# A change to a kernel

A Trainium2 kernel in raw Bass. Each change is traced through the code before it is run; then its result is given, and at the end why.

## The inputs

From the reference program:

~~~python
kernel_name = 'mk_decoder_preln_d1_seqx_r4_3ad1a2'
~~~

The reference program's inputs, by name, type and shape:

~~~text
x: float32 [4, 1024, 256]
ctx_1024: float32 [4, 77, 256]
mask_BxSxS2_ik1: int32 [4, 1024, 77]
L0_attn_Wq: float32 [256, 256]
L0_attn_bq: float32 [256]
L0_attn_Wk: float32 [256, 64]
L0_attn_bk: float32 [64]
L0_attn_Wv: float32 [256, 64]
L0_attn_bv: float32 [64]
L0_attn_Wo: float32 [256, 256]
L0_attn_bo: float32 [256]
L0_xattn_Wq: float32 [16, 256, 64]
L0_xattn_Wk: float32 [16, 256, 64]
L0_xattn_Wv: float32 [16, 256, 64]
L0_xattn_Wo: float32 [1024, 256]
L0_ffn_ln_scale: float32 [256]
L0_ffn_ln_bias: float32 [256]
L0_ffn_gate_w: float32 [8, 256]
L0_ffn_Wg: float32 [8, 256, 512]
L0_ffn_Wu: float32 [8, 256, 512]
L0_ffn_Wd: float32 [8, 512, 256]
L0_ffn_sWg: float32 [256, 512]
L0_ffn_sWu: float32 [256, 512]
L0_ffn_sWd: float32 [512, 256]
~~~

## The kernel

This version passes the check below. Parts that the changes do not touch are left out, as marked.

~~~python
import math
import concourse.bass as bass
from concourse import mybir
from contextlib import ExitStack
F32 = mybir.dt.float32
F32R = mybir.dt.float32r
BF16 = mybir.dt.bfloat16
I32 = mybir.dt.int32
U32 = mybir.dt.uint32
ALU = mybir.AluOpType
ACT = mybir.ActivationFunctionType
AX = mybir.AxisListType
P = 128
# ... lines 14 to 18 left out
NT = B * TB
# ... lines 20 to 45 left out
def at(i, per, plus):
    return i * per + plus
def peeled(i, below):
    return isinstance(i, int) and i < below
# ... lines 50 to 60 left out
def load_group(eng, T, i, slot):
    g, b, e = i // B, i % B, slot % 2
    KS, QS = T["KS"].bitcast(F32), T["QS"].bitcast(F32)
    for r in range(2):
        top = r * ROWS
        eng.dma_start(KS[top:top + 2 * HD, slot, :],
                      T["k_parts"][b, 0:1, g, :, :].to_broadcast([2, HD, S])).then_inc(T["loaded"][e], 16)
# ... lines 68 to 72 left out
def phase_qkv(nc, T):
    X, ident, VA, q_parts, k_parts = T["X"], T["ident"], T["VA"], T["q_parts"], T["k_parts"]
    with ExitStack() as ctx:
        def sb(name, shape, dt=F32):
            return ctx.enter_context(nc.sbuf_tensor(name, shape, dt))
        def sem(name):
            return ctx.enter_context(nc.semaphore(name))
# ... lines 80 to 145 left out
        def _(pool):
# ... lines 147 to 149 left out
            pool.affine_select(out=ident[:, :], in_=ident[:, :], compare_op=ALU.not_equal, fill=1.0,
# ... lines 151 to 163 left out
        def _(dve):
            def step(quad):
# ... lines 166 to 188 left out
                if t := quad(0):
                    i, e = t
                    if not peeled(i, 2):
                        dve.wait_ge(xn_done, at(i, QUAD, -QUAD))
                        dve.sem_inc(T["waited_dve"], 1)
                    dve.wait_ge(stats_done, at(i, QUAD, QUAD))
                    dve.sem_inc(T["waited_dve"], 1)
# ... lines 196 to 206 left out
        def _(act):
# ... lines 208 to 213 left out
            act.activation(VA[:, :, :, :].rearrange("p g t v -> p (g t v)"), ident[:, 0:1].to_broadcast([P, NG * TB * VW]),
                           ACT.Copy, scale=0.0).then_inc(va_set, 1)
            act.wait_ge(va_set, 1)
            act.activation(VA[:, :, :, HD:HD + 1].rearrange("p g t v -> p (g t) v"),
                           ident[:, 0:1].rearrange("p (a v) -> p a v", a=1).to_broadcast([P, NG * TB, 1]),
# ... lines 219 to 295 left out
def phase_attention(nc, T):
    VA, OU, QS, KS, m_parts = T["VA"], T["OU"], T["QS"], T["KS"], T["m_parts"]
    loaded = T["loaded"]
    with ExitStack() as ctx:
        def sb(name, shape, dt=F32):
            return ctx.enter_context(nc.sbuf_tensor(name, shape, dt))
        def sem(name):
            return ctx.enter_context(nc.semaphore(name))
# ... lines 304 to 325 left out
        exp_done = sem("exp_done")
# ... lines 327 to 362 left out
        def _(pool):
# ... lines 364 to 367 left out
            def values(i, e):
                if not (isinstance(i, int) and i < 2):
                    pool.wait_ge(pv_done, count(i, NC, -NC))
                    pool.sem_inc(T["waited_pool"], 1)
                pool.tensor_copy(VG[:, e, :, :], VA[:, i, :, :]).then_inc(v_copied, 1)
            def maxima(g):
                pool.wait_ge(v_copied, g // 2 + 1)
                pool.wait_ge(neg_done, g + 1)
                if g:
                    pool.wait_ge(mt_done, g)
                    pool.sem_inc(T["waited_pool"], 1)
# ... lines 379 to 415 left out
        def _(act):
# ... lines 417 to 420 left out
            def exps(i):
                for u in range(NU):
                    k, a = divmod(u, 2)
                    act.wait_ge(b_done, count(i, NU, u + 1))
                    if a == 0 and (k >= 4 or not (isinstance(i, int) and i < 1)):
                        act.wait_ge(pv_done, count(i, NC, k - 3))
                    act.activation(PT[:, k % 4, 2 * a:2 * a + 2, :].rearrange("p h n -> p (h n)"),
                                   psB[:, u % 2, :, :].rearrange("p a n -> p (a n)"), ACT.Exp, scale=SCALE).then_inc(exp_done, 1)
                    if u == LAG - 2 and not (isinstance(i, int) and i < 1):
                        take_out(count(i, 1, -1), 1)
                    if u == NC + LAG - 2:
                        take_out(i, 0)
            for i in range(NG):
                exps(i)
            take_out(NG - 1, 1)
        @block.tensor
        def _(pe):
            def pass_a(i, slot, v, r):
                h, t, n = unit_a(v, r)
                m, top = 2 * v + r, r * ROWS
                if not (isinstance(i, int) and i == 0 and m < RING):
                    pe.wait_ge(max_taken, count(i, 2 * NU, bank_free(slot, m)))
                pe.matmul(psA[:, bank_of(slot, m), :], QS[top:top + KQ, slot, h // 2, t * P:(t + 1) * P],
                          KS[top:top + KQ, slot, n * HALF:(n + 1) * HALF], start=True, stop=True).then_inc(a_done, 1)
            def pass_b(i, slot, u, r, first):
                k, a = divmod(u, 2)
                half, c = divmod(k, TB)
                top = r * ROWS
                if first and not (isinstance(i, int) and i == 0 and u < 2):
                    pe.wait_ge(exp_done, count(i, NU, u - 1))
                mm = pe.matmul(psB[:, u % 2, r, :], KS[top:top + KM, slot, c * P:(c + 1) * P],
                               QS[top:top + KM, slot, a, half * HALF:(half + 1) * HALF], start=True, stop=True)
                if not first:
                    mm.then_inc(b_done, 1)
            def times_values(i, e, w):
                k, q = divmod(w, 2)
                half, c = divmod(k, TB)
                cols = slice(q * HALF // 2, (q + 1) * HALF // 2)
                if q == 0:
                    pe.wait_ge(exp_done, count(i, NU, 2 * k + 2))
                if c == 0 and q == 0:
                    if half == 0:
                        pe.wait_ge(v_copied, count(i, 1, 1))
                    if half or not (isinstance(i, int) and i < 1):
                        pe.wait_ge(out_copied, count(i, 2, half))
                for h in range(GH):
                    mm = pe.matmul(psO[h * VW:(h + 1) * VW, 0, cols], VG[:, e, c, :], PT[:, k % 4, h, cols],
                                   start=(c == 0 and q == 0), stop=(c == TB - 1 and q == 1))
                if q == 1:
                    mm.then_inc(pv_done, 1)
            def group(i, slot):
                e = slot % 2
                for u in range(NU):
                    if u % NC == 0:
                        pe.wait_ge(rows_set[u // NC], NROWS * (i + 1))
                    ahead = 0 if u < NU - NC - LEAD else 1
                    has_a = i + ahead < NG
                    if u == NU - NC - LEAD and has_a:
                        pe.wait_ge(loaded[1 - e], NLOAD * ((i + 1) // 2 + 1))
                    for r in range(2):
                        if has_a:
                            pass_a(i + ahead, (slot + ahead) % SLOTS, (u + NC + LEAD) % NU, r)
                        pass_b(i, slot, u, 1 - r, r == 0)
                    if u >= LAG:
                        times_values(i, e, u - LAG)
                    elif i:
                        times_values(i - 1, 1 - e, u - LAG + NU)
            pe.wait_ge(loaded[0], NLOAD)
            for v in range(NC + LEAD):
                for r in range(2):
                    pass_a(0, 0, v, r)
            for i in range(NG):
                group(i, i % SLOTS)
            for u in range(NU, NU + LAG):
                times_values(NG - 1, 1, u - LAG)
EARLY_TILES = 24
XH = 16
XD = 64
SC = 77
XW = XH * XD
NPR = XH // 2
NPK = -(-XH * SC // P)
CX = B * SC
SBANKS = [(0, 6), (6, 6), (12, 4)]
XSCALE = XD ** -0.5
NEG = -1e10
NEG_RAW = NEG / XSCALE
def phase_self_out(nc, T):
    X, OU, ident = T["X"], T["OU"], T["ident"]
    with ExitStack() as ctx:
        def sb(name, shape, dt=F32):
            return ctx.enter_context(nc.sbuf_tensor(name, shape, dt))
        def sem(name):
            return ctx.enter_context(nc.semaphore(name))
        wo = sb("wo_sb", [P, KD, D])
        bo = sb("bo_sb", [P, D])
        OT = sb("OT", [P, 2, NKV, P])
        recip = sb("recip", [P, 2, NH])
        ON = sb("ON", [P, 2, D])
        ONT = sb("ONT", [P, 2, KD, P])
        assert nc.sbuf_base <= T["context_from"]
        psR = ctx.enter_context(nc.psum_tensor("psR", [P, 2, HALF], F32))
        psU = ctx.enter_context(nc.psum_tensor("psU", [P, 2, HALF], F32))
        psY = ctx.enter_context(nc.psum_tensor("psY", [P, 2, HALF], F32))
        w_in = sem("so_w_in")
        bias_added = sem("so_bias_added")
        sums_in = [sem("so_sums_in_even"), sem("so_sums_in_odd")]
        rows_done = sem("so_rows_done")
        recip_done = sem("so_recip_done")
        norm_done = sem("so_norm_done")
        turned = sem("so_turned")
        turned_in = sem("so_turned_in")
        y_done = sem("so_y_done")
        x_added = sem("so_x_added")
        block = ctx.enter_context(nc.Block())
        @block.sync
        def _(sp):
            sp.dma_start(wo[:, :, :], T["Wo"].rearrange("(k p) n -> p k n", p=P)).then_inc(w_in, 16)
            sp.dma_start(bo[:, :], T["bo"].rearrange("(a n) -> a n", a=1).to_broadcast([P, D])).then_inc(w_in, 16)
            def load(i, e):
                if not peeled(i, 2):
                    sp.wait_ge(rows_done, at(i, 1, -1))
                sp.dma_start(OT[:, e, :, :], OU[:, :, bass.ds(i * P, P)]).then_inc(sums_in[e], 16)
            load(0, 0)
            load(1, 1)
            with sp.Fori(1, NT // 2) as j:
                load(j * 2, 0)
                load(j * 2 + 1, 1)
            for e in range(2):
                sp.wait_ge(sums_in[e], 16 * (NT // 2))
        @block.gpsimd
        def _(pool):
            pool.wait_ge(w_in, 32)
            with pool.Fori(0, NT) as i:
                pool.tensor_tensor(X[:, i, :], X[:, i, :], bo[:, :], ALU.add).then_inc(bias_added, 1)
                pool.wait_ge(bias_added, at(i, 1, 1))
        @block.tensor
        def _(pe):
            pe.wait_ge(w_in, 32)
            def step(tile):
                if t := tile(2):
                    i, e = t
                    pe.wait_ge(turned_in, at(i, 1, 1))
                    if not peeled(i, 2):
                        pe.wait_ge(x_added, at(i, 1, -1))
                    for k in range(KD):
                        mm = pe.matmul(psY[:, e, 0:D], ONT[:, e, k, :], wo[:, k, :], start=(k == 0), stop=(k == KD - 1))
                    mm.then_inc(y_done, 1)
                if t := tile(1):
                    i, e = t
                    pe.wait_ge(norm_done, at(i, 1, 1))
                    if not peeled(i, 2):
                        pe.wait_ge(turned_in, at(i, 1, -1))
                    for k in range(KD):
                        mm = pe.transpose(psU[:, e, k * P:(k + 1) * P], ON[:, e, k * P:(k + 1) * P], ident[:, :])
                    mm.then_inc(turned, 1)
                if t := tile(0):
                    i, e = t
                    pe.wait_ge(sums_in[e], at(i - e, 8, 16))
                    if not peeled(i, 2):
                        pe.wait_ge(norm_done, at(i, 1, -1))
                    for g in range(NKV):
                        mm = pe.transpose(psR[:, e, g * P:(g + 1) * P], OT[:, e, g, :], ident[:, :])
                    mm.then_inc(rows_done, 1)
            staggered(pe, NT, (0, 1, 2), step)
        @block.vector
        def _(dve):
            def step(tile):
                if t := tile(0):
                    i, e = t
# ... lines 591 to 597 left out
                    dve.tensor_tensor(ON[:, e, :].rearrange("p (h d) -> p h d", d=HD), rows[:, :, 0:HD],
                                      recip[:, e, :].rearrange("p (h a) -> p h a", a=1).to_broadcast([P, NH, HD]),
# ... lines 600 to 617 left out
def context_places(nc, T):
    sizes = {"cx_keys": [P, NPR, CX], "cx_rows": [SC, B, D], "cx_turned": [P, KD, CX], "cx_wk": [P, KD, XW], "cx_wq": [P, NPR, D],
# ... lines 620 to 622 left out
    for name, shape in sizes.items():
        T[name] = nc.alloc_sbuf_tensor_at(name, shape, F32, offset=offset)
        offset += 4 * math.prod(shape[1:])
        if name == "cx_wv":
            assert offset >= T["context_from"] + 4 * B * KD * NPK * P
# ... lines 628 to 637 left out
def phase_context(nc, T):
    ident, VO, mx_kept, mx_in = T["ident"], T["VO"], T["mx_kept"], T["mx_in"]
    KX, cx, cxT, wk, wq, wv, wo, VX, VT = (T[f"cx_{n}"] for n in ("keys", "rows", "turned", "wk", "wq", "wv", "wo", "values", "products"))
    with ExitStack() as ctx:
        def sem(name):
            return ctx.enter_context(nc.semaphore(name))
        MA = T["MX"] = nc.alloc_sbuf_tensor_at("cx_mx", [P, B, 2, KD, XH * SC], F32R, offset=T["place"]["MX_place"])
        assert nc.sbuf_base <= T["context_from"] and T["place"]["VO"] == T["place"]["MX_place"] + 4 * 2 * 2 * KD * XH * SC
# ... lines 646 to 658 left out
        def pair_columns(ap, r):
            return ap[:, :, 2 * r * SC:(2 * r + 2) * SC].rearrange("p b (h n) -> p h b n", h=2)
# ... lines 661 to 672 left out
        def _(pool):
            pool.wait_ge(m_done, UNITS)
            pool.wait_ge(v_done, NPR)
            pool.memset(VT[:, :, :, XH * SC:], 0.0).then_inc(padded, 1)
        @block.tensor
        def _(pe):
# ... lines 679 to 693 left out
            for b in range(B):
                for k in range(KD):
                    mm = pe.transpose(psP[:, k, b * SC:(b + 1) * SC], cx[:, b, k * P:(k + 1) * P], ident[0:SC, 0:SC])
# ... lines 697 to 712 left out
                    pe.wait_ge(k_in, NPR)
                scores(KD * r + 1)
            for u in range(UNITS):
                if u < 3:
                    pe.wait_ge(low_in, UNITS - 2 + u)
                else:
                    pe.wait_ge(p_in[(u - 3) % 2], (u - 3) // 2 + 1)
                if u % KD == 0:
                    pe.wait_ge(v_in, u // KD + 1)
                by_heads(u + UNITS, wo, VX, p_done)
            for engine in p_in:
                pe.wait_ge(engine, UNITS // 2)
            pe.wait_ge(padded, 1)
            for n in range(BACK):
                b, pair = divmod(n, NPK // 2)
                if n >= BACK_RING:
                    pe.wait_ge(r_in[n % 2], (n - BACK_RING) // 2 + 1)
                for half in range(2):
                    for k in range(KD):
                        mm = pe.transpose(bank_back(n)[:, half * D + k * P:half * D + (k + 1) * P],
                                          VT[:, b, k, (2 * pair + half) * P:(2 * pair + half + 1) * P], ident[:, :])
                mm.then_inc(r_done, 1)
        def back(n):
            b, pair = divmod(n, NPK // 2)
            return VO[:, b, 2 * pair:2 * pair + 2, :], bank_back(n).rearrange("p (c n) -> p c n", n=D)
        @block.vector
        def _(dve):
            def low(u):
                r, k = divmod(u, KD)
                dve.wait_ge(high_in, u + 1)
                dve.tensor_tensor(pair_columns(MA[:, :, 1, k, :], r), pair_banks(u), pair_columns(MA[:, :, 0, k, :], r),
                                  ALU.subtract).then_inc(low_in, 1)
            for r in range(NPR):
                low(KD * r)
                dve.wait_ge(v_done, r + 1)
                dve.tensor_copy(VX[:, r, :], psP[:, r % 2, 0:CX]).then_inc(v_in, 1)
                low(KD * r + 1)
            dve.wait_ge(m_done, UNITS)
            for u in range(1, UNITS, 2):
                dve.wait_ge(p_done, u + 1)
                dve.tensor_copy(pair_columns(VT[:, :, u % KD, :], u // KD), pair_banks(u + UNITS)).then_inc(p_in[1], 1)
            dve.wait_ge(mx_in, 64)
            for n in range(1, BACK, 2):
                dve.wait_ge(r_done, n + 1)
                to, source = back(n)
                dve.tensor_copy(to, source).then_inc(r_in[1], 1)
        @block.scalar
        def _(act):
            act.wait_ge(turned, 1)
            act.activation(cxT[:, :, :], psP[:, :, 0:CX], ACT.Copy).then_inc(turned_in, 1)
            for r in range(NPR):
                act.wait_ge(k_done, r + 1)
                act.activation(KX[:, r, :], psP[:, r % 2, 0:CX], ACT.Copy).then_inc(k_in, 1)
            for u in range(UNITS):
                r, k = divmod(u, KD)
                act.wait_ge(m_done, u + 1)
                act.activation(pair_columns(MA[:, :, 0, k, :], r), pair_banks(u), ACT.Copy).then_inc(high_in, 1)
            act.wait_ge(v_done, NPR)
            for u in range(0, UNITS, 2):
                act.wait_ge(p_done, u + 1)
                act.activation(pair_columns(VT[:, :, u % KD, :], u // KD), pair_banks(u + UNITS), ACT.Copy).then_inc(p_in[0], 1)
            act.wait_ge(mx_in, 64)
            for n in range(0, BACK, 2):
                act.wait_ge(r_done, n + 1)
                to, source = back(n)
                act.activation(to, source, ACT.Copy).then_inc(r_in[0], 1)
def phase_cross(nc, T):
    X, XF, LG, ident, MX, VO = T["X"], T["XF"], T["LG"], T["ident"], T["MX"], T["VO"]
    mx_kept, mx_in = T["mx_kept"], T["mx_in"]
    with ExitStack() as ctx:
        def sb(name, shape, dt=F32):
            return ctx.enter_context(nc.sbuf_tensor(name, shape, dt))
        def sem(name):
            return ctx.enter_context(nc.semaphore(name))
        mask = sb("mask_sb", [P, 2, SC], I32)
        stats = sb("x_stats", [P, 2, 6])
        mean_var = sb("x_mean_var", [P, 2, 2])
        var_eps = sb("x_var_eps", [P, 2])
        neg_half = sb("x_neg_half", [P, 1])
        rstd = sb("x_rstd", [P, 2])
# ... lines 793 to 798 stand in the diff
        row_sum = sb("x_row_sum", [P, 2, XH])
        recip = sb("x_recip", [P, XH])
        ET = sb("x_ET", [P, NPK, P])
        gate = sb("gate_sb", [P, KD, NE])
        affine = sb("affine_sb", [P, 2, KD])
        n_stats = sb("n_stats", [P, 2, 2, 6])
        n_mean_var = sb("n_mean_var", [P, 2, 2, 2])
        n_var_eps = sb("n_var_eps", [P, 2, 2])
        n_rstd = sb("n_rstd", [P, 2, 2])
        xr = sb("n_xr", [P, 2, D])
        xrT = sb("n_xrT", [P, 2, KD, P])
        psS = ctx.enter_context(nc.psum_tensor("psS", [P, 3, HALF], F32))
        psE = ctx.enter_context(nc.psum_tensor("psE", [P, 3, HALF], F32))
        psX = ctx.enter_context(nc.psum_tensor("psX", [P, 1, HALF], F32))
        psY = ctx.enter_context(nc.psum_tensor("psYx", [P, 1, HALF], F32))
        L_LN, L_XT, L_S, L_SM, L_E, L_Y, L_XF, L_XR, L_RT, L_LM, L_LG = LAGS = range(11)
        EARLY = 6
        RX, LX = slice(D, 2 * D), slice(D, D + NE)
        EBANKS = [(0, 4), (4, 4), (8, NPK - 8)]
        mask_in = [sem("x_mask_in_even"), sem("x_mask_in_odd")]
        const = sem("x_const")
        w_in = sem("n_w_in")
        shared_in, shared_high, shared_low, kept = sem("x_shared_in"), sem("x_shared_high"), sem("x_shared_low"), sem("x_kept")
        n_stats_done = [sem("n_stats1"), sem("n_stats2")]
        n_mv_done = [sem("n_mv1"), sem("n_mv2")]
        n_veps_done = [sem("n_veps1"), sem("n_veps2")]
        n_rstd_done = [sem("n_rstd1"), sem("n_rstd2")]
# ... lines 826 to 832 stand in the diff
        rstd_done = sem("x_rstd_done")
        xn_done = sem("x_xn_done")
        xt_done, xt_high, xt_in = sem("x_xt_done"), sem("x_xt_high"), sem("x_xt_in")
        s_done, s_in = sem("x_s_done"), sem("x_s_in")
        max_done = sem("x_max_done")
        neg_done = sem("x_neg_done")
        exp_done = sem("x_exp_done")
        sum_done = sem("x_sum_done")
        recip_done = sem("x_recip_done")
        scaled = sem("x_scaled")
        e_done, e_in = sem("x_e_done"), sem("x_e_in")
        y_done, y_in = sem("x_y_done"), sem("x_y_in")
        block = ctx.enter_context(nc.Block())
        def by_head(A, e):
            return A[:, e, 0:XH * SC].rearrange("p (h n) -> p h n", n=SC)
        def over_keys(ap):
            return ap.rearrange("p (h a) -> p h a", a=1).to_broadcast([P, XH, SC])
        @block.sync
        def _(sp):
            sp.dma_start(gate[:, :, :], T["gateT"].rearrange("(k p) n -> p k n", p=P)).then_inc(w_in, 16)
            sp.dma_start(affine[:, :, :], T["affine"]).then_inc(w_in, 16)
            mk = T["mask"].rearrange("b (t p) n -> (b t) p n", p=P)
            for n, (w, raw) in enumerate(zip(("sWg", "sWu", "sWd"), T["shared_raw"])):
                sp.dma_start(raw[:, :, :], T[w].rearrange("(k p) n -> p k n", p=P)).then_inc(shared_in, 16)
            def load(i):
                if i >= 2:
                    sp.wait_ge(s_in, 3 * (i - 2) + 3)
                sp.dma_start(mask[:, i % 2, :], mk[i, :, :]).then_inc(mask_in[i % 2], 16)
            def load_products(b):
                sp.wait_ge(mx_in, 32 * b)
                for part in range(2):
                    sp.dma_start(MX[:, b % 2, part, :, :].bitcast(F32), mx_kept[b, part, :, :, :]).then_inc(mx_in, 16)
            def keep(i):
# ... lines 866 to 871 stand in the diff
                for b in (2, 3):
                    if i == (b - 1) * TB + 3:
# ... lines 874 to 879 stand in the diff
                sp.wait_ge(mask_in[e], 16 * (NT // 2))
        @block.gpsimd
        def _(pool):
# ... lines 883 to 897 stand in the diff
                    pool.tensor_tensor(rstd[:, e:e + 1], var_eps[:, e:e + 1], neg_half[:, :], ALU.pow).then_inc(rstd_done, 1)
                    pool.wait_ge(rstd_done, at(i, 1, 1))
                if (t := tile(L_E)) and isinstance(t[0], int) and t[0] < len(T["shared_split"]):
                    n = t[0]
                    high, low = T["shared_split"][n]
                    pool.wait_ge(shared_high, n + 1)
                    pool.tensor_tensor(low[:, :, :], T["shared_raw"][n][:, :, :], high[:, :, :], ALU.subtract).then_inc(shared_low, 1)
                    pool.wait_ge(shared_low, n + 1)
                for n, lag in enumerate((L_Y, L_XF)):
                    if t := tile(lag):
                        i, e = t
                        pool.wait_ge(n_veps_done[n], at(i, 1, 1))
                        pool.tensor_tensor(n_rstd[:, n, e:e + 1], n_var_eps[:, n, e:e + 1], neg_half[:, :], ALU.pow).then_inc(n_rstd_done[n], 1)
                        pool.wait_ge(n_rstd_done[n], at(i, 1, 1))
            staggered(pool, NT, LAGS, step)
        @block.tensor
        def _(pe):
            def step(tile):
                def scores(banks):
                    if t := tile(L_S):
                        i, e = t
                        pe.wait_ge(xt_in, at(i, 1, 1))
                        pe.wait_ge(mx_in, 32 * (i // TB) + 32)
                        for n in banks:
                            first, heads = SBANKS[n]
                            if not peeled(i, 1):
                                pe.wait_ge(s_in, at(i, 3, n - 2))
                            for k in range(KD):
                                for a, b in PRODUCTS:
                                    mm = pe.matmul(psS[:, n, 0:heads * SC], xnT[a][:, e, k, :],
                                                   MX[:, i // TB % 2, b, k, first * SC:(first + heads) * SC],
                                                   start=(k == 0 and (a, b) == PRODUCTS[0]), stop=(k == KD - 1 and (a, b) == PRODUCTS[-1]))
                            mm.then_inc(s_done, 1)
                scores([0, 1])
                if t := tile(L_XT):
                    i, e = t
                    if not peeled(i, 1):
                        pe.wait_ge(xt_in, at(i, 1, 0))
                    if (t := tile(L_RT)) and not peeled(t[0], 1):
                        pe.wait_ge(rt_in, at(t[0], 1, 0))
                    pe.wait_ge(xn_done, at(i, 1, 1))
                    for k in range(KD):
                        mm = pe.transpose(psX[:, 0, k * P:(k + 1) * P], xn[:, e, k * P:(k + 1) * P], ident[:, :])
                    mm.then_inc(xt_done, 1)
                scores([2])
                if t := tile(L_E):
                    i, e = t
                    pe.wait_ge(scaled, at(i, 1, 1))
                    for n, (first, tiles) in enumerate(EBANKS):
                        if not peeled(i, 1):
                            pe.wait_ge(e_in, at(i, 3, n - 2))
                        for c in range(tiles):
                            mm = pe.transpose(psE[:, n, c * P:(c + 1) * P], PX[:, e, (first + c) * P:(first + c + 1) * P], ident[:, :])
                        mm.then_inc(e_done, 1)
                if t := tile(L_LM):
                    i, e = t
                    if isinstance(i, int) and i == 0:
                        pe.wait_ge(w_in, 32)
                    pe.wait_ge(rt_in, at(i, 1, 1))
                    if not peeled(i, 1):
                        pe.wait_ge(l_in, at(i, 1, 0))
                    if t := tile(L_Y):
                        pe.wait_ge(y_in, at(t[0], 1, 1))
                    for k in range(KD):
                        mm = pe.matmul(psY[:, 0, LX], xrT[:, e, k, :], gate[:, k, :], start=(k == 0), stop=(k == KD - 1))
                    mm.then_inc(l_done, 1)
                if t := tile(L_E):
                    i, e = t
                    if not peeled(i, 1):
                        pe.wait_ge(y_in, at(i, 1, 0))
                    for c in range(NPK):
                        if c % 4 == 0:
                            pe.wait_ge(e_in, at(i, 3, c // 4 + 1))
                        mm = pe.matmul(psY[:, 0, 0:D], ET[:, c, :], VO[:, i // TB, c, :], start=(c == 0), stop=(c == NPK - 1))
                    mm.then_inc(y_done, 1)
                if t := tile(L_RT):
                    i, e = t
                    if not peeled(i, 1):
                        pe.wait_ge(rt_in, at(i, 1, 0))
                    if t := tile(L_XT):
                        pe.wait_ge(xt_in, at(t[0], 1, 1))
                    pe.wait_ge(xr_done, at(i, 1, 1))
                    for k in range(KD):
                        mm = pe.transpose(psX[:, 0, RX][:, k * P:(k + 1) * P], xr[:, e, k * P:(k + 1) * P], ident[:, :])
                    mm.then_inc(rt_done, 1)
            staggered(pe, NT, LAGS, step)
        @block.vector
        def _(dve):
            dve.wait_ge(const, 2)
            def norm(n, e):
                if n is None:
                    return stats[:, e, :], stats_done, mean_var[:, e, :], mv_done, var_eps[:, e:e + 1], veps_done
                return (n_stats[:, n, e, :], n_stats_done[n], n_mean_var[:, n, e, :], n_mv_done[n],
                        n_var_eps[:, n, e:e + 1], n_veps_done[n])
            def take_stats(n, t, source):
                i, e = t
                out, done, *_ = norm(n, e)
                dve.bn_stats(out, source[:, i, :]).then_inc(done, 1)
            def aggregate(n, t):
                i, e = t
                source, source_done, out, done, *_ = norm(n, e)
                dve.wait_ge(source_done, at(i, 1, 1))
                dve.sem_inc(T["waited_dve"], 1)
                dve.bn_aggr(out, source).then_inc(done, 1)
            def add_eps(n, t):
                i, e = t
                _, _, source, source_done, out, done = norm(n, e)
                dve.wait_ge(source_done, at(i, 1, 1))
                dve.tensor_scalar(out, source[:, 1:2], LN_EPS, None, ALU.add).then_inc(done, 1)
            def step(tile):
                if t := tile(L_SM):
                    i, e = t
                    dve.wait_ge(s_in, at(i, 3, 3))
                    dve.tensor_reduce(row_max[:, e, :], by_head(SX, e), axis=AX.X, op=ALU.max).then_inc(max_done, 1)
                    dve.wait_ge(max_done, at(i, 1, 1))
                    if not peeled(i, 2):
                        dve.wait_ge(exp_done, at(i, XH, -XH))
                    dve.tensor_scalar(neg_max[:, e, :], row_max[:, e, :], -XSCALE, None, ALU.mult).then_inc(neg_done, 1)
                if t := tile(L_E):
                    i, e = t
                    dve.wait_ge(exp_done, at(i, XH, XH))
                    dve.reciprocal(recip[:, :], row_sum[:, e, :]).then_inc(recip_done, 1)
                    dve.wait_ge(recip_done, at(i, 1, 1))
                    dve.tensor_tensor(by_head(PX, e), by_head(PX, e), over_keys(recip[:, :]), ALU.mult).then_inc(scaled, 1)
                if t := tile(L_Y):
                    i, e = t
                    dve.wait_ge(y_done, at(i, 1, 1))
                    dve.tensor_tensor(X[:, i, :], psY[:, 0, 0:D], X[:, i, :], ALU.add).then_inc(y_in, 1)
                if t := tile(L_LG):
                    i, e = t
                    dve.wait_ge(l_done, at(i, 1, 1))
                    dve.tensor_copy(LG[:, i, :], psY[:, 0, LX]).then_inc(l_in, 1)
                ln, own = tile(L_LN), tile(L_Y)
                if ln:
                    take_stats(None, ln, X)
                if own:
                    i, e = own
                    dve.wait_ge(y_in, at(i, 1, 1))
                    if not peeled(i, 2):
                        dve.wait_ge(xf_done, at(i, 1, -1))
                    dve.sem_inc(T["waited_dve"], 1)
                    take_stats(0, own, X)
                for stage in (aggregate, add_eps):
                    if ln:
                        stage(None, ln)
                    if own:
# ... lines 1044 to 1050 stand in the diff
                        dve.sem_inc(T["waited_dve"], 1)
                        dve.copy_predicated(by_head(SX, e)[:, first:first + heads, :],
                                            mask[:, e, :].rearrange("p (a n) -> p a n", a=1).to_broadcast([P, heads, SC]),
                                            psS[:, n, 0:heads * SC].rearrange("p (h n) -> p h n", n=SC)).then_inc(s_in, 1)
                if t := tile(L_XT):
                    i, e = t
                    dve.wait_ge(xt_high, at(i, 1, 1))
                    dve.tensor_tensor(xnT[1][:, e, :, :], psX[:, 0, 0:D].rearrange("p (k n) -> p k n", n=P), xnT[0][:, e, :, :],
                                      ALU.subtract).then_inc(xt_in, 1)
                if t := tile(L_XF):
                    i, e = t
                    dve.wait_ge(n_rstd_done[0], at(i, 1, 1))
                    dve.tensor_scalar(XF[:, i, :], X[:, i, :], n_mean_var[:, 0, e, 0:1], n_rstd[:, 0, e:e + 1],
                                      ALU.subtract, ALU.mult).then_inc(xf_done, 1)
                if t := tile(L_XR):
                    i, e = t
                    dve.wait_ge(n_rstd_done[1], at(i, 1, 1))
                    if not peeled(i, 2):
                        dve.wait_ge(rt_done, at(i, 1, -1))
                    dve.tensor_scalar(xr[:, e, :], XF[:, i, :], n_mean_var[:, 1, e, 0:1], n_rstd[:, 1, e:e + 1],
                                      ALU.subtract, ALU.mult).then_inc(xr_done, 1)
                if t := tile(L_XF):
                    i, e = t
                    dve.wait_ge(xf_done, at(i, 1, 1))
                    if not peeled(i, 2):
                        dve.wait_ge(xr_done, at(i, 1, -1))
                    dve.sem_inc(T["waited_dve"], 1)
                    take_stats(1, t, XF)
                if t := tile(L_LN):
                    i, e = t
                    dve.wait_ge(rstd_done, at(i, 1, 1))
                    if not peeled(i, 2):
                        dve.wait_ge(xt_done, at(i, 1, -1))
                    dve.tensor_scalar(xn[:, e, :], X[:, i, :], mean_var[:, e, 0:1], rstd[:, e:e + 1],
                                      ALU.subtract, ALU.mult).then_inc(xn_done, 1)
                if t := tile(L_XF):
                    aggregate(1, t)
                    add_eps(1, t)
            staggered(dve, NT, LAGS, step)
        @block.scalar
        def _(act):
            def step(tile):
                def exps(heads):
                    if t := tile(L_SM):
                        i, e = t
                        act.wait_ge(neg_done, at(i, 1, 1))
                        if heads[0] == 0 and not peeled(i, 2):
                            act.wait_ge(e_done, at(i, 3, -3))
                        for h in heads:
                            cols = slice(h * SC, (h + 1) * SC)
                            act.activation(PX[:, e, cols], SX[:, e, cols], ACT.Exp, scale=XSCALE, bias=neg_max[:, e, h:h + 1],
                                           accum_out=row_sum[:, e, h:h + 1]).then_inc(exp_done, 1)
                if t := tile(L_LM):
                    i, e = t
                    if isinstance(i, int) and i == 0:
                        act.wait_ge(w_in, 32)
                    act.wait_ge(rt_done, at(i, 1, 1))
                    if not peeled(i, 2):
                        act.wait_ge(l_done, at(i, 1, -1))
                    for k in range(KD):
                        ins = act.activation(xrT[:, e, k, :], psX[:, 0, RX][:, k * P:(k + 1) * P], ACT.Identity,
                                             scale=affine[:, 0, k:k + 1], bias=affine[:, 1, k:k + 1])
                    ins.then_inc(rt_in, 1)
                exps(range(0, EARLY))
                if t := tile(L_E):
                    i, e = t
                    for n, (first, tiles) in enumerate(EBANKS):
                        act.wait_ge(e_done, at(i, 3, n + 1))
                        if n == 0 and not peeled(i, 1):
                            act.wait_ge(y_done, at(i, 1, 0))
                        act.activation(ET[:, first:first + tiles, :], psE[:, n, 0:tiles * P].rearrange("p (c n) -> p c n", n=P),
                                       ACT.Copy).then_inc(e_in, 1)
                if t := tile(L_XT):
                    i, e = t
                    act.wait_ge(xt_done, at(i, 1, 1))
                    if not peeled(i, 2):
                        act.wait_ge(s_done, at(i, 3, -3))
                    act.activation(xnT[0][:, e, :, :], psX[:, 0, 0:D].rearrange("p (k n) -> p k n", n=P), ACT.Copy).then_inc(xt_high, 1)
                if (t := tile(L_S)) and isinstance(t[0], int) and t[0] < len(T["shared_split"]):
                    n = t[0]
                    act.wait_ge(shared_in, 16 * 3)
                    act.activation(T["shared_split"][n][0][:, :, :], T["shared_raw"][n][:, :, :], ACT.Copy).then_inc(shared_high, 1)
                exps(range(EARLY, XH))
# ... lines 1134 to 1149 left out
def shared_places(nc, T):
    offset = (nc.sbuf_usable_end - 24 * 1024) // 32 * 32
    T["shared_from"] = offset
# ... lines 1153 to 1166 left out
def phase_ffn(nc, T):
# ... lines 1168 to 1173 left out
    with ExitStack() as ctx:
        def sb(name, shape, dt=F32):
            return ctx.enter_context(nc.sbuf_tensor(name, shape, dt))
        def sem(name):
            return ctx.enter_context(nc.semaphore(name))
        def psum(name, banks):
            return ctx.enter_context(nc.psum_tensor(name, [P, banks, HALF], F32))
# ... lines 1181 to 1190 left out
        assert nc.sbuf_base <= T["shared_from"]
# ... lines 1192 to 1204 left out
        before = table("r_before", [P, P])
# ... lines 1206 to 1226 left out
        assert place[0] <= T["place"]["WD"] + 4 * NE * KF * D
# ... lines 1228 to 1241 left out
        exp_done = sem("r_exp_done")
# ... lines 1243 to 1271 left out
        def columns(ap, q, n):
            return ap[:, q * HOT:(q + 1) * HOT, :].rearrange("p t (c a) -> p (t c) a", a=1).to_broadcast([P, COLS, n])
        def numbers(ap, n):
            return ap[:, :].rearrange("p (a n) -> p a n", a=1).to_broadcast([P, COLS, n])
# ... lines 1276 to 1336 left out
        def _(pool):
            pool.memset(ones[:, :], 1.0).then_inc(const, 1)
            pool.wait_ge(const, 1)
            pool.affine_select(out=before[:, :], in_=ones[:, :], compare_op=ALU.is_gt, fill=0.0,
# ... lines 1341 to 1457 left out
        def _(dve):
            def over_e(ap):
                return ap.rearrange("p (t a) -> p t a", a=1).to_broadcast(A3)
            def over_t(ap):
                return ap.rearrange("p (a e) -> p a e", a=1).to_broadcast(A3)
            def route():
# ... lines 1464 to 1472 left out
                dve.wait_ge(exp_done, 1)
# ... lines 1474 to 1596 left out
        def _(act):
# ... lines 1598 to 1625 left out
            def beside(s):
                if s == 0:
                    act.wait_ge(max_off, 1)
                    act.activation(ex[:, :, :], ex[:, :, :], ACT.Exp).then_inc(exp_done, 1)
# ... lines 1630 to 1636 left out
def decoder_layer(nc, T):
    with ExitStack() as ctx:
# ... lines 1639 to 1641 left out
        def sb(stack, name, shape, dt=F32):
            T["place"][name] = -(-nc.sbuf_base // 32) * 32
            T[name] = stack.enter_context(nc.sbuf_tensor(name, shape, dt))
# ... lines 1645 to 1650 left out
        T["mx_kept"] = dram("mx_kept", [B, 2, P, KD, XH * SC], F32)
        T["mx_in"] = ctx.enter_context(nc.semaphore("mx_in"))
        T["waited_dve"] = ctx.enter_context(nc.semaphore("waited_dve"))
        T["waited_pool"] = ctx.enter_context(nc.semaphore("waited_pool"))
# ... lines 1655 to 1670 left out
        with ExitStack() as cross:
            sb(cross, "MX_place", [P, 2, 2, KD, XH * SC], F32R)
# ... lines 1673 to 1714 left out
    T = {name: nc.dram_tensor(f"in_{name}", a.shape, mybir.dt.from_np(a.dtype), kind="ExternalInput").ap()
         for name, a in arrays.items()}
# ... lines 1717 to 1720 left out
~~~

## The check

Each version is built for the chip and then run in the instruction-level simulator with its race detector on. The run must end, and the outputs must be finite and agree with the reference within bounds. A version can fail by a data race, a semaphore race, a deadlock, NaN or inf, wrong values, a read of memory that it has not written, or a refusal by the build. The simulator fills memory that was never written with NaN and refuses most reads of bytes that still belong to an earlier tile.

## Change 1, to the kernel above

~~~diff
--- before.py
+++ after.py
@@ -793,6 +793,7 @@
         xn = sb("x_xn", [P, 2, D])
         xnT = [sb(f"x_xnT{part}", [P, 2, KD, P], F32R) for part in range(2)]
         SX = sb("x_scores", [P, 2, XH * SC])
+        masked = sb("x_masked", [P, XH * SC])
         PX = sb("x_probs", [P, 2, NPK * P])
         row_max = sb("x_row_max", [P, 2, XH])
         neg_max = sb("x_neg_max", [P, 2, XH])
@@ -826,7 +827,8 @@
         xf_done, xr_done = sem("n_xf_done"), sem("n_xr_done")
         rt_done, rt_in = sem("n_rt_done"), sem("n_rt_in")
         l_done, l_in = sem("n_l_done"), sem("n_l_in")
-        filled = sem("x_filled")
+        masked_set = sem("x_masked_set")
+        filled = [sem("x_filled_even"), sem("x_filled_odd")]
         stats_done = sem("x_stats_done")
         mv_done = sem("x_mv_done")
         veps_done = sem("x_veps_done")
@@ -866,6 +868,13 @@
                 sp.wait_ge(xf_done, i + 1)
                 sp.dma_start(T["xf_rows"][i * P:(i + 1) * P, :], XF[:, i, :]).then_inc(kept, 16)
                 sp.dma_start(T["acc"][i * P:(i + 1) * P, :], X[:, i, :]).then_inc(kept, 16)
+            def fill(i):
+                if i == 0:
+                    sp.wait_ge(masked_set, 1)
+                if i >= 2:
+                    sp.wait_ge(exp_done, XH * (i - 1))
+                sp.dma_start(SX[:, i % 2, :], masked[:, :]).then_inc(filled[i % 2], 16)
+            fill(0)
             for i in range(NT + L_XF):
                 if i < NT:
                     load(i)
@@ -874,6 +883,8 @@
                         load_products(b)
                 if i >= L_XF:
                     keep(i - L_XF)
+                if 1 <= i - 1 < NT:
+                    fill(i - 1)
             sp.wait_ge(mx_in, 32 * B)
             sp.wait_ge(kept, 16 * 2 * NT)
             for e in range(2):
@@ -883,15 +894,10 @@
             pool.memset(neg_half[:, :], -0.5).then_inc(const, 1)
             pool.wait_ge(const, 1)
             pool.memset(PX[:, :, XH * SC:NPK * P], 0.0).then_inc(const, 1)
+            pool.memset(masked[:, :], NEG_RAW).then_inc(masked_set, 1)
             pool.wait_ge(const, 2)
+            pool.wait_ge(masked_set, 1)
             def step(tile):
-                if t := tile(L_S):
-                    i, e = t
-                    if not peeled(i, 2):
-                        pool.wait_ge(exp_done, at(i, XH, -XH))
-                        pool.sem_inc(T["waited_pool"], 1)
-                    pool.memset(SX[:, e, :], NEG_RAW).then_inc(filled, 1)
-                    pool.wait_ge(filled, at(i, 1, 1))
                 if t := tile(L_LN):
                     i, e = t
                     pool.wait_ge(veps_done, at(i, 1, 1))
@@ -1044,7 +1050,7 @@
                         stage(0, own)
                 if t := tile(L_S):
                     i, e = t
-                    dve.wait_ge(filled, at(i, 1, 1))
+                    dve.wait_ge(filled[e], at(i - e, 8, 16))
                     dve.wait_ge(mask_in[e], at(i - e, 8, 16))
                     for n, (first, heads) in enumerate(SBANKS):
                         dve.wait_ge(s_done, at(i, 3, n + 1))
~~~

### Trace

1. Hunks in order.
 - `masked` [P, XH*SC] fp32 is added in SBUF between `SX` and `PX`.
 - Semaphore `filled` becomes `masked_set` plus the pair `filled[0..1]`.
 - sync gains `fill(i)`, a DMA from `masked` to `SX[:, i % 2, :]`. `fill(0)` runs before the loop and `fill(i - 1)` runs at the end of trip i.
 - Pool sets `masked` once. The per-tile memset of `SX`, its `exp_done` wait, its `waited_pool` increment and its own `filled` wait are removed.
 - DVE waits on `filled[e]` at `at(i - e, 8, 16)` before `copy_predicated`.

2. Source of the fill. `pool.memset(masked[:, :], NEG_RAW).then_inc(masked_set, 1)` writes all 1232 columns. `fill(0)` executes `sp.wait_ge(masked_set, 1)` before its DMA. Later fills follow on the same sequencer, which has passed that wait. `masked` is never rewritten, so all 32 reads are safe. Both sides are SBUF fp32 with the same count, so the DMA neither casts nor touches PSUM, and a plain copy from sync is legal. Each side has 128 partitions outermost.

3. Shapes. `SBANKS` ends at 16 heads and SC=77, so XH*SC=1232. `SX[:, e, :]` is also 1232 wide, so the whole slot is covered. The value is the same `NEG_RAW`.

4. Semaphore values. `at(i - e, 8, 16)` is 8(i-e)+16.
 - i=0 waits for 16 on even, and i=1 waits for 16 on odd.
 - i=2 waits for 32 on even, which is its second fill.
 - i=17 gives 8*16+16=144, which is nine odd fills (1,3,...,17).
 - i=31 gives 256, which is sixteen odd fills.

 Each count is the full 16 per fill.

5. Can two DMAs in flight on one semaphore meet the same wait? The Trainium skill's DMA page warns that a shared semaphore can fill early from a later DMA. `fill(i)` and `fill(i+2)` share one. `fill(i+2)` waits for `exp_done` at XH*(i+1), which includes every exp of tile i. Those exps follow `neg_done`, which follows `max_done`, which follows `s_in`. DVE raises `s_in` for tile i only after it passed `filled[e]` for tile i. So at most one fill per parity is outstanding.

6. Reuse of an `SX` slot. `fill(2)` waits for `exp_done` 16, meaning tile 0's 16 exps. `fill(3)` waits for 32, and `fill(31)` waits for 480=16*30, which covers tile 29. The removed Pool wait was 16i-16, the same number. The max reduction over the slot precedes the exps through `max_done` and `neg_done`, so it is ordered too. The increments sit on the activations themselves and mark their completion.

7. The next write to the slot is `copy_predicated`, after DVE's wait on the full count. Its read-modify use of the slot therefore sees the DMA's data. `by_head(SX, e)` is read by DVE only after `s_in`.

8. Could sync deadlock? Lags are LN 0, XT 1, S 2, SM 3, XF 6. Trip i issues `load(i)`, perhaps products, `keep(i-6)`, then `fill(i-1)`.
 - Trip 0: only load 0; `fill(0)` is already issued.
 - Trip 1: the test `1 <= 0` fails, so there is no fill.
 - Trip 2: `load(2)` waits for `s_in` 3, tile 0's masking, which needs `fill(0)`. `fill(1)` then goes out with no slot wait.
 - Trip 3: `load(3)` waits for `s_in` 6, which needs `fill(1)` from trip 2. `fill(2)` waits for tile 0's exps.
 - Trip 10: `load(10)` needs tile 8's masking, and `fill(8)` went out in trip 9. `keep(4)` waits for `xf_done` 5, reached in DVE step 10. Before that point DVE step 10 needs `filled` for tile 8 only. `fill(9)` waits for 16*8, the exps of tile 7, in step 10.
 - Trip 32: there is no load. `fill(31)` waits for 480, the exps of tile 29, in step 32. DVE needs it in step 33.
 - Trips 33 to 37: only `keep`.

 Every wait leads to a fill issued in an earlier trip, so no cycle forms. The startup wait on `masked_set` depends only on Pool's memsets and `const`.

9. Does moving `load_products` matter? It stays in place; b=2 at trip 11 follows `load(11)`, whose `s_in` 30 covers tile 9. Tiles 0 to 7 have finished reading that `MX` half.

10. Removed Pool waits. Pool's remaining work waits on its own producers: `veps_done`, `shared_high`, `n_veps_done`. Does overwriting `rstd[:, e]` for tile i rest on the removed `exp_done` wait? DVE raises `veps_done` for tile i after its `xn` for tile i-2, in an earlier step, and ScalarE/VectorE queues are strict FIFO. `n_rstd` follows its counterpart the same way. No other printed consumer depended on Pool's old `exp_done` wait. Readers of `waited_pool`, if any, are in omitted lines.

11. End of phase. Sync does not wait for the fills itself, but DVE waits for all 16 per parity (256 each), so no fill remains outstanding.

12. Space. `masked` takes 1232*4=4928 bytes. From the shapes KD=2, D=256, and the printed indexing suggests NT=32: X and XF 65536, VO 40960, MX 39424, ident 512, which is 146432. The phase's own tensors, padded to 32, come to about 37024 before and 41952 after. That makes about 188384 plus LG and anything unseen. If about 212,800 bytes are usable, `shared_from` is about 188,200. The total reaches that boundary. What occupies the bytes from there is in omitted lines, and the value of `sbuf_usable_end` is not printed. No overlap follows from printed lines, but the margin is a real risk: a failure would be a refusal or tail tensors such as `xrT` meeting the shared weights.

13. Weighing. Synchronisation, counts and values all close. The riskiest new access is the DMA into a reused `SX` slot, closed by `sp.wait_ge(exp_done, XH * (i - 1))` and `dve.wait_ge(filled[e], at(i - e, 8, 16))`. The remaining doubt is the 4928 bytes, which the printed lines do not decide. The forecast is a pass with moderate confidence.

Verdict before the run: it passes the check (chance of passing: 60 in 100).

### Result

The version read memory that it had not written, or went out of bounds.

~~~text
RuntimeError: Attempt to read data for sbuf tensor swg_high_12013 (id: 52) accessed memory that's potentially conflicting with
  - n_xrT (line 784, 
~~~

## Trying a fix

Step 12 of the trace named this fault. Adding `masked` costs 1232*4 = 4928 bytes and pushes the phase's last tensor, `n_xrT`, across `T["shared_from"]`, likely where `swg_high` starts. The message, cut after line 784, names that overlap. `masked` must shrink: it holds one value.

~~~diff
--- before.py
+++ after.py
@@ -794,5 +794,5 @@
         xnT = [sb(f"x_xnT{part}", [P, 2, KD, P], F32R) for part in range(2)]
         SX = sb("x_scores", [P, 2, XH * SC])
-        masked = sb("x_masked", [P, XH * SC])
+        masked = sb("x_masked", [P, SC])
         PX = sb("x_probs", [P, 2, NPK * P])
         row_max = sb("x_row_max", [P, 2, XH])
@@ -874,5 +874,6 @@
                 if i >= 2:
                     sp.wait_ge(exp_done, XH * (i - 1))
-                sp.dma_start(SX[:, i % 2, :], masked[:, :]).then_inc(filled[i % 2], 16)
+                sp.dma_start(by_head(SX, i % 2),
+                             masked[:, :].rearrange("p (a n) -> p a n", a=1).to_broadcast([P, XH, SC])).then_inc(filled[i % 2], 16)
             fill(0)
             for i in range(NT + L_XF):
~~~

`masked` now takes 308 bytes, padded to 320, so every tensor behind it, `n_xrT` included, moves down 4608 bytes. That leaves 320 bytes over the passing kernel, and a slack smaller than that is the main risk. The DMA reads the 77 columns 16 times and still writes each of the 1232 columns once. Partitions stay outermost, and counts and waits are unchanged. A refused step of 0 in an SBUF source seems unlikely. Chance of passing: 86 in 100.

The patched version passed the check.

The run confirms that a source of 77 columns, repeated 16 times, fits and gives right values; the version was not run on a chip. The patch cures the fault and keeps the whole change, giving up only one contiguous source row per partition. How many bytes of slack remain is not shown. `phase_cross` could also carry `assert nc.sbuf_base <= T["shared_from"]`, which is printed only in `phase_ffn`. The lines that place `swg_high` are left out, so that it starts the area is a guess; the message shows only that it and `n_xrT` share bytes.

## Why change 1 failed

Two live tensors may not share bytes; the rule comes from the simulator's refusal and from the fixed start in `shared_places`. Before the change, only the smaller sum of the phase's tensors kept them below it; no printed assertion in `phase_cross` did. A chip would likely be harmed (not run): ScalarE writes the split weights in early steps and then `xrT` for every tile, overwriting weights kept for later.

The trace in hindsight. Step 12 went wrong. It reached 188384 "plus LG" against about 188,200, already past it, yet wrote "The total reaches that boundary" and "No overlap follows from printed lines". Its own 37024 only comes out with 64 padded bytes for `gate`, which fits NE=8. `dve.tensor_copy(LG[:, i, :], psY[:, 0, LX])` fills NE values for each tile, so `LG` takes 32*8*4 = 1024 bytes. That is 189408, or about 1,200 over, if the step's inferred usable end holds. With the patch the same sum is 184800.

Step 13 then ranked the synchronised `SX` slot above the bytes and forecast a pass. The counts in steps 4 to 8 recount correctly, and the patched version keeps that protocol. No run showed a second fault.

To carry over. When a tensor is added to a bump-allocated phase that runs beside tensors at fixed addresses, add up every live tensor below the end of its allocations in bytes and compare that end with the lowest fixed address above the phase whose bytes are live at the same time. A sum already past that address is a finding, even when some terms are still missing.
